# A change to a kernel

A Trainium2 kernel in raw Bass. Each change is traced through the code before it is run; then its result is given, and at the end why.

## The inputs

From the reference program:

~~~python
kernel_name = 'mk_hybrid_d1_jaxref_r4_a2e620'
~~~

The reference program's inputs, by name, type and shape:

~~~text
L0_attn_a_x: float32 [32, 512, 256]
L0_attn_a_causal_mask: bool [1, 1, 512, 512]
L0_attn_a_W_qkv: float32 [256, 768]
L0_attn_a_W_out: float32 [256, 256]
L0_attn_b_Wq: float32 [256, 256]
L0_attn_b_Wk: float32 [64, 256]
L0_attn_b_Wv: float32 [64, 256]
L0_attn_b_Wo: float32 [256, 256]
L0_attn_b_q_gain: float32 [16]
L0_attn_b_pair_mix: float32 [8, 2, 2]
L0_ffn_W1: float32 [1024, 256]
L0_ffn_b1: float32 [1024]
L0_ffn_W2: float32 [256, 1024]
L0_ffn_b2: float32 [256]
~~~

## The kernel

This version passes the check below. Parts that the changes do not touch are left out, as marked.

~~~python
from contextlib import ExitStack
import numpy as np
import concourse.bass as bass
from concourse import mybir
ALU = mybir.AluOpType
ACT = mybir.ActivationFunctionType
X = mybir.AxisListType.X
F32 = mybir.dt.float32
F32R = mybir.dt.float32r
BF16 = mybir.dt.bfloat16
P = 128
NSEQ, S, D = 32, 512, 256
NT = S // P
KB = D // P
H, HD = 16, 16
HB = H // KB
HV = HD + 1
VW = 2 * HD
FF = 4 * D
FB = FF // P
# ... lines 21 to 31 left out
UPS, DOWNS = 5, 4
ROOT_GUESS = 0x5F3759DF
SAFE_SCORE = 40.0
_WIDTHS = dict(ident=P, causal=P, heads=HB * HV, parity=2, qodd=P, qfirst=P,
# ... lines 36 to 41 left out
def constants():
# ... lines 43 to 48 left out
    head = np.repeat(np.arange(HB), HV)[None, :]
# ... lines 50 to 64 left out
def build(nc, x, w_qkv, w_out, w_b, wo_b, gain, mix, w1, b1, w2, b2, const, out):
    with ExitStack() as ctx:
        def sb(name, shape, dt=F32):
            return ctx.enter_context(nc.sbuf_tensor(name, shape, dt))
        def sem(name):
            return ctx.enter_context(nc.semaphore(name))
# ... lines 71 to 82 left out
        w1t = sb("w1t", [P, KB, FF], F32R)
        w2t = sb("w2t", [P, FB, D], F32R)
        b1c = sb("b1c", [P, FB])
# ... lines 86 to 96 left out
        class Norm:
            def __init__(self, n):
# ... lines 99 to 112 left out
                self.lo = sem(n + "lo_ready")
        at, ff = Norm("at_"), Norm("ff_")
        f_r = sb("f_r", [P, 2, S])
        f_hh = sb("f_hh", [P, 2, S], F32R)
# ... lines 117 to 126 left out
        a_state = sb("a_state", [P, NT - 1, KB, HB, VW])
# ... lines 128 to 150 left out
        Q = [ctx.enter_context(nc.psum_tensor(f"Q{n}", [P, S], F32)) for n in range(4)]
        HID = [ctx.enter_context(nc.psum_tensor(f"HID{n}", [P, S], F32)) for n in range(2)]
        Y = [ctx.enter_context(nc.psum_tensor(f"Y{n}", [P, S], F32)) for n in range(2)]
# ... lines 154 to 156 left out
        st_wb = st_b[:, 4 * D:4 * D + KB * NB]
        st_ffn = ((x2[:].rearrange("p t d -> p (t d)"), x3[:].rearrange("p t d -> p (t d)")),
                  (ff.xn[:].rearrange("p t d -> p (t d)"), f_r[:].rearrange("p b n -> p (b n)")))
        loaded_first, loaded, setup, rounded, abs_sums, setup_pe, thr_set, quantised, prepared, ones_set = (sem(n) for n in (
            "qkv_weights_loaded", "weights_loaded", "setup_steps", "weights_rounded", "abs_row_sums", "abs_sum_ready", "thresholds_ready",
            "quantise_steps", "weights_prepared", "constants_set"))
        pool_gate, dve_gate = sem("pool_gate"), sem("dve_gate")
# ... lines 164 to 176 stand in the diff
             "rotated", "sine_products", "cosine_products", "qk_normed", "stack_hi", "stack_lo", "qk_transposed", "qk_evacuated",
             "scores_for_max", "max_ready", "scores_even_groups", "scores_odd_groups", "exp_ready", "numerators",
             "numerators_evacuated", "numerators_turned", "denominators", "normalised",
# ... lines 180 to 185 stand in the diff
            return HID[(t, t + 1, t)[j] % 2]
        QK_ORDER = (2, 3, 0, 1)
        def table(name, t, lo, hi):
            return C[name].rearrange("p (t d) -> p t d", t=NT)[:, t, lo:hi].unsqueeze(1).broadcast_to([P, H + KVH, hi - lo])
        block = ctx.enter_context(nc.Block())
        N_LOADS = 10
        N_PREPARED = 9
# ... lines 193 to 221 left out
        def _(sp):
# ... lines 223 to 226 left out
            def load(a):
                if needed(a * NT):
                    sp.wait_ge(a_out, a * NT)
                src = x[a] if isinstance(a, int) else x[bass.ds(a, 1)].rearrange("o s d -> (o s) d")
                sp.dma_start(x0[:], src.rearrange("(t p) d -> p t d", p=P)).then_inc(x_in, 16)
# ... lines 232 to 234 left out
            for half in range(2):
                sp.dma_start(st_ffn[1][half].rearrange("p (k n) -> p k n", k=FB // 2),
# ... lines 237 to 242 left out
            sp.dma_start(b1c[:], b1).then_inc(loaded, 16)
# ... lines 244 to 266 left out
        def _(pe):
            pe.wait_ge(ones_set, 5)
            def sum_rows():
                pe.wait_ge(abs_sums, 4)
                for half in range(2):
                    mm = pe.matmul(Y[0][:, 0:2], ones_f[:], gsum[:, half::2], start=(half == 0), stop=(half == 1))
                mm.then_inc(setup_pe, 1)
            def three(dst, lhs, rhs, n, start=True, last=True, loose=False):
                mm = None
                for k in range(n):
                    (lh, ll), (rh, rl) = lhs(k), rhs(k)
                    for j, (a, b) in enumerate(((lh, rh), (lh, rl), (ll, rh))):
                        mm = pe.matmul(dst, a, b, start=(start and k == 0 and j == 0), stop=(last and k == n - 1 and j == 2),
                                       skip_group_check=loose)
                return mm
            def norm_half(n, turn, hf, bank):
                pe.wait_ge(n.normed, turn * NT + 2 * hf + 2)
                for k in range(KB):
                    for t in range(2):
                        mm = pe.transpose(bank[:, k * D + t * P:k * D + (t + 1) * P],
                                          n.xn[:, 2 * hf + t, k * P:(k + 1) * P], ident)
                mm.then_inc(n.turned, 1)
            def norm_transpose(n, turn, banks):
                for hf in range(2):
                    norm_half(n, turn, hf, banks[hf])
            def at_half(turn, hf, own, carry, b=None):
# ... lines 293 to 296 left out
                if hf:
                    pe.wait_ge(at.lo, turn * 2 + 1)
                elif own is not None:
                    pe.wait_ge(f_act, own * FB + 3)
                else:
                    pe.wait_ge(f_act, (carry + 1) * FB)
                norm_half(at, turn, hf, HID[0])
            def f_norm(turn):
# ... lines 305 to 325 stand in the diff
                pe.wait_ge(f_lo, turn * FB + fb + 1)
                if fb == 0:
                    if needed(turn * 2):
                        pe.wait_ge(f_out, turn * 2)
                    for j, y in enumerate(Y):
                        rows = slice(2 * BR * j, 2 * BR * j + 2 * BR)
                        pe.matmul(y[:], share[rows, :], b2r[rows].rearrange("p t n -> p (t n)"), start=True, stop=False,
                                  skip_group_check=True)
                for t in tiles:
                    for j, h in enumerate((f_hh, f_hl)):
                        mm = pe.matmul(Y[t // 2][:, (t % 2) * D:(t % 2 + 1) * D], h[:, fb % 2, t * P:(t + 1) * P],
                                       w2t[:, fb, :], start=False, stop=(fb == FB - 1 and j == 1), skip_group_check=True)
                if NT - 1 in tiles:
                    mm.then_inc(f_w2, 1)
            def f_unit(turn, k):
                if turn is not None:
                    if k + 1 < FB:
                        f_up(turn, k + 1)
# ... lines 344 to 347 left out
            def alone(own, carry, last):
                for k in range(FB - DOWNS):
                    carried(carry, k)
                if own is not None:
                    f_norm(own)
                    for k in range(-1, FB if last else DOWNS):
# ... lines 354 to 358 left out
            def norm_for_a(s):
                pe.wait_ge(a_sm, (s.a + 1) * 16)
                norm_transpose(at, first_turn(s.next_a), Q)
            def qk(a, j, b_done=None):
# ... lines 363 to 365 left out
                if j == 0:
                    pe.wait_ge(at.lo, first_turn(a) * 2 + 2)
                    if b_done is not None:
                        pe.wait_ge(b_ex, (b_done + 1) * 2 * NBL)
                if j >= 2:
                    pe.wait_ge(a_rq_s, a * 4 + j - 1)
                three(Q[j % 2][:], lambda k: (wqkv_h[:, k, m * P:(m + 1) * P], wqkv_l[:, k, m * P:(m + 1) * P]),
                      lambda k: (at.xh[:, k, :], at.xl[:, k, :]), KB).then_inc(a_qk, 1)
            def qkv(b, t, a_done):
                if b is None:
                    return
                if t == 0:
                    pe.wait_ge(at.lo, second_turn(b) * 2 + 2)
                    pe.wait_ge(a_sm, a_done * 16)
                if t >= 2:
                    pe.wait_ge(b_v_s, b * NT + t - 1)
                three(Q[t % 2][:, 0:NB],
                      lambda k: (at.xh[:, k, t * P:(t + 1) * P], at.xl[:, k, t * P:(t + 1) * P]),
                      lambda k: (wb_h[:, k, :], wb_l[:, k, :]), KB).then_inc(b_qkv, 1)
            def program(guarded):
                def phase1(s):
                    a, n, own, carry = s.a, first_turn(s.a), second_turn(s.c), first_turn(s.b)
# ... lines 388 to 394 stand in the diff
                        if own is not None:
                            f_norm(own)
                    def next_norm(half):
                        at_half(turn_b, half, own, carry)
                    def values(pair):
                        if pair == 0 and needed(b_done * NT):
                            pe.wait_ge(b_out, b_done * NT)
                            pe.wait_ge(b_yn, b_done * NT)
                        for half in range(2):
                            t = 2 * pair + half
                            mm = three(Q[2 + pair][:, half * D:(half + 1) * D],
# ... lines 406 to 408 left out
                        mm.then_inc(a_vp, 1)
                    def turn_keys(pair):
                        pe.wait_ge(a_v_s, a * 2 + pair + 1)
                        if pair == 0:
                            pe.wait_ge(a_ph, a * 4 + 2)
                        for ch in ((0, 1), (2,))[pair]:
                            for k in range(KB):
# ... lines 416 to 436 stand in the diff
                            pe.wait_ge(a_kt_s, (a + 1) * 2)
# ... lines 438 to 453 stand in the diff
                            if ch:
                                for j in range(4):
                                    k, e = divmod(j, 2)
                                    pe.matmul(Q[3][VW * j:VW * (j + 1), cols], a_state[:, ch - 1, k, 2 * r + e, :],
                                              a_qT[:, k, ch * P:(ch + 1) * P],
                                              start=(r == 0), stop=False, skip_group_check=True)
                            for j in range(4):
                                k, e = divmod(j, 2)
                                mm = pe.matmul(Q[3][VW * j:VW * (j + 1), cols], a_v[:, ch, k * HB + 2 * r + e, :],
                                               a_s[:, ch % 2, r, j * P:(j + 1) * P],
                                               start=(ch == 0 and r == 0), stop=True, skip_group_check=True)
                                if r == 3:
                                    mm.then_inc(a_o, 1)
                    def turn_numer(ch):
# ... lines 468 to 473 stand in the diff
                    def turn_y(ch):
                        pe.wait_ge(a_yn, a * NT + ch + 1)
                        for k in range(KB):
                            mm = pe.transpose(Q[2][:, k * P:(k + 1) * P], a_y[:, k * P:(k + 1) * P], ident)
                        mm.then_inc(a_t, 1)
                    def project(ch):
                        pe.wait_ge(a_l, a * NT + ch + 1)
                        three(Q[2][:, 0:D], lambda k: (a_yh[:, k, :], a_yl[:, k, :]),
                              lambda k: (wout_h[:, k, :], wout_l[:, k, :]), KB).then_inc(a_p, 1)
                    if a is None:
                        alone(own, carry, s.last)
                        if s.b is not None:
                            norm_for_b(s)
                            for t in range(NT):
                                qkv(s.b, t, NSEQ)
                        return
                    up(5)
                    up(6)
                    qk(a, 2)
                    values(0)
                    down(4)
                    values(1)
                    qk(a, 3)
                    up(7)
                    down(5)
                    turn_keys(0)
                    down(6)
# ... lines 501 to 536 stand in the diff
                    numer(3, 1)
                    project(2)
                    qkv(s.b, 0, a + 1)
                    turn_numer(3)
                    up(3)
                    up(4)
                    turn_y(3)
                    down(2)
                    project(3)
                    qkv(s.b, 1, a + 1)
                    qkv(s.b, 2, a + 1)
                    down(3)
                    qkv(s.b, 3, a + 1)
                def phase2(s):
                    b, n, own, carry = s.b, second_turn(s.b), first_turn(s.a), second_turn(s.c)
                    a_done = NSEQ if s.a is None else s.a + 1
                    turn_a = first_turn(s.next_a)
# ... lines 554 to 559 stand in the diff
                    def own_norm():
                        if own is not None:
                            f_norm(own)
                    def next_norm(half):
                        at_half(turn_a, half, own, carry, b)
                    def turn_qk(t, j):
                        if j == 0:
# ... lines 567 to 569 left out
                        elif t == 0:
                            if j == 0:
                                pe.wait_ge(a_out, a_done * NT)
                        elif t == 1:
                            pe.wait_ge(b_te, b * 12 + 3 - j)
                        elif own is not None:
                            pe.wait_ge(f_act, own * FB + t - 1 + j)
                        else:
                            pe.wait_ge(f_act, (carry + 1) * FB)
                        if t == 3 and j == 0:
                            pe.wait_ge(b_te, b * 12 + 9)
                        src = b_ks[:, t % 2] if j == 2 else b_qs[:, t % 2, 8 * j:8 * j + 8]
                        src = src.rearrange("p h s d -> p (h s d)")
                        for r in range(2 if j == 2 else REP):
                            mm = pe.transpose(turn_bank(t, j)[:, r * P:(r + 1) * P].bitcast(F32R),
                                              src[:, r * P:(r + 1) * P], ident_r[:])
                        mm.then_inc(b_t, 1)
# ... lines 587 to 589 left out
                    def for_max(bl, g2, nk):
# ... lines 591 to 593 left out
                        for gp in range(2):
                            for rp in range(2):
                                mm = pe.matmul(dst[:, 2 * gp + rp, :],
                                               b_qT[64 * g2:64 * g2 + 64, gp, bl, rp * P:(rp + 1) * P],
                                               keys(bl, g2, gp, nk), start=False, stop=True, skip_group_check=True)
                        mm.then_inc(b_mm, 1)
# ... lines 600 to 608 left out
                    def scores(bl):
                        j = b * NBL + bl
                        if bl % 2 == 0:
                            pe.wait_ge(b_te, b * 12 + 3 * (bl // 2) + 3)
                        if bl == 0:
                            pe.wait_ge(b_v_s, (b + 1) * NT)
                        if not guarded:
                            if bl:
                                pe.wait_ge(b_ex, j * 2 - 1)
                            mask(bl, 0)
                            if bl:
                                pe.wait_ge(b_ex, j * 2)
                            mask(bl, 1)
                            for gp in range(2):
                                for g2 in range(2):
                                    mm = score(bl, g2, gp)
                                    if gp:
                                        mm.then_inc(b_s[g2], 1)
                            return
                        for g2 in range(2):
                            if bl:
                                pe.wait_ge(b_ex, j * 2 - 1 + g2)
                            for_max(bl, g2, W if bl == 0 else P)
                            pe.wait_ge(b_mx, j * 2 + g2 + 1)
                            mask(bl, g2)
                            for gp in range(2):
                                score(bl, g2, gp)
                            for u in range(4):
                                mm = pe.matmul(Q[g2][:, u * P:(u + 1) * P],
                                               b_m[:, bl % 2, 4 * g2 + u:4 * g2 + u + 1].broadcast_to([P, P]),
                                               neg_ident[:], start=False, stop=True, skip_group_check=True)
                            mm.then_inc(b_s[g2], 1)
                    def numer(bl):
                        t, e = divmod(bl, 2)
                        if e == 0:
                            if t:
                                pe.wait_ge(b_ne, b * NT + t)
                            else:
                                pe.wait_ge(b_v_s, (b + 1) * NT)
                                pe.wait_ge(b_te, b * 12 + 5)
                            if t == 1:
                                pe.wait_ge(b_vm_s, (b + 1) * 32)
                        pe.wait_ge(b_ex, (b * NBL + bl + 1) * 2)
                        v = b_v[:, t] if e or t == 0 else b_vm[:, t]
                        for g in range(KVH):
                            gp, g2 = divmod(g, 2)
                            pe.matmul(Q[3][VW * g:VW * (g + 1), e * REP * W:(e + 1) * REP * W], v[:, g, :],
                                      b_p[:, e, g2, gp * REP * W:(gp + 1) * REP * W],
                                      start=(e == 0), stop=True, skip_group_check=True).then_inc(b_o, 1)
                    def turn_numer(t):
# ... lines 659 to 663 left out
                        for i in range(2):
                            for rp in range(2):
                                mm = pe.transpose(Q[2][:, (2 * i + rp) * P:(2 * i + rp + 1) * P],
                                                  b_nT[:, 2 * rp + i], ident)
                        mm.then_inc(b_nt, 1)
                    def turn_y(t):
                        pe.wait_ge(b_yn, b * NT + t + 1)
                        for i in range(2):
                            mm = pe.transpose(Q[2][:, i * P:(i + 1) * P], b_y[:, i * P:(i + 1) * P], ident)
                        mm.then_inc(b_t2, 1)
# ... lines 674 to 677 left out
                    if b is None:
                        alone(own, carry, False)
# ... lines 680 to 683 left out
                    up(5)
                    up(6)
                    down(4)
                    up(7)
                    down(5)
# ... lines 689 to 691 left out
                    scores(0)
                    down(6)
                    scores(1)
# ... lines 695 to 697 left out
                    down(7)
                    turn_qk(1, 2)
                    numer(0)
                    numer(1)
                    scores(2)
                    up(0)
                    turn_numer(0)
                    up(1)
                    scores(3)
                    turn_y(0)
                    numer(2)
                    down(0)
                    turn_qk(2, 0)
                    numer(3)
                    turn_qk(2, 1)
                    down(1)
# ... lines 714 to 716 left out
                    scores(4)
                    turn_numer(1)
                    up(2)
                    turn_y(1)
                    scores(5)
                    numer(4)
# ... lines 723 to 725 left out
                    numer(5)
                    next_norm(0)
                    scores(6)
                    turn_numer(2)
                    up(3)
                    scores(7)
                    numer(6)
                    turn_y(2)
                    next_norm(1)
                    numer(7)
                    project(2)
                    down(2)
# ... lines 738 to 742 left out
                    up(4)
                    down(3)
# ... lines 745 to 751 left out
        def _(act):
# ... lines 753 to 760 left out
            def norm_hi(n, turn, banks, halves=range(2)):
                for hf in halves:
                    act.wait_ge(n.turned, turn * 2 + hf + 1)
                    act.activation(n.xh[:, :, hf * D:(hf + 1) * D],
                                   banks[hf][:, :].rearrange("p (k n) -> p k n", k=KB), ACT.Copy).then_inc(n.hi, 1)
            def f_norm(turn):
# ... lines 767 to 779 stand in the diff
                        f_relu(carry, k)
                if own is not None:
                    f_norm(own)
                    for k in range(FB if last else UPS):
                        f_relu(own, k)
            def norm_for_b(s, banks, halves=range(2)):
                done = NSEQ if s.a is None else s.a + 1
                act.wait_ge(a_qk, done * 4)
                act.wait_ge(a_vp, done * 2)
                norm_hi(at, second_turn(s.b), banks, halves)
            def norm_for_a(s, banks, halves=range(2)):
                if s.b is not None:
                    act.wait_ge(b_qkv, (s.b + 1) * NT)
                else:
                    act.wait_ge(a_qk, (s.a + 1) * 4)
                    act.wait_ge(a_vp, (s.a + 1) * 2)
                norm_hi(at, first_turn(s.next_a), banks, halves)
# ... lines 797 to 805 left out
                    act.wait_ge(b_o, b * NBL * KVH)
                act.activation(b_v[:, t, :, 0:HD], Q[t % 2][:, QK:NB].rearrange("p (h j) -> p h j", h=KVH),
                               ACT.Copy).then_inc(b_v_s, 1)
            def program(guarded):
                def phase1(s):
                    a, own, carry = s.a, second_turn(s.c), first_turn(s.b)
# ... lines 812 to 818 stand in the diff
                    def next_norm(half):
                        if s.b is not None:
                            norm_for_b(s, AT_HID, (half,))
                    def values(pair):
                        act.wait_ge(a_vp, a * 2 + pair + 1)
                        if pair == 0 and needed(a * NT * 4):
                            act.wait_ge(a_o, a * NT * 4)
                        act.activation(a_v[:, 2 * pair:2 * pair + 2, :, 0:HD],
                                       Q[2 + pair][:, :].rearrange("p (t h j) -> p t h j", t=2, h=H), ACT.Copy).then_inc(a_v_s, 1)
                    def keys(pair):
                        act.wait_ge(a_kn, a * 2 + pair + 1)
                        if pair == 0 and needed(a * 3):
                            act.wait_ge(a_u, a * 3)
                        n = (2, 1)[pair]
                        act.activation(a_kt[:, 2 * pair:2 * pair + n, :],
                                       Q[2 + pair][:, 0:n * D].rearrange("p (t n) -> p t n", t=n), ACT.Copy).then_inc(a_kt_s, 1)
                    def qk_exp(j):
                        act.wait_ge(a_qk, a * 4 + j + 1)
                        if needed(a * 4 + j - 1):
                            act.wait_ge(a_ph, a * 4 + j - 1)
                        if j == 1 and s.b is not None:
                            act.wait_ge(b_nt, s.b * NT)
                        act.activation(a_eq[:, j % 2, :], Q[j % 2][:], ACT.Exp).then_inc(a_eq_s, 1)
                        act.activation(a_relu[:, j % 2, :], Q[j % 2][:], ACT.Relu).then_inc(a_rq_s, 1)
                    def evacuate_numer(ch):
                        act.wait_ge(a_o, (a * NT + ch + 1) * 4)
                        if needed(a * NT + ch):
                            act.wait_ge(a_nt, a * NT + ch)
                        act.activation(a_nT, Q[3][:, :].rearrange("p (r q) -> p r q", r=4), ACT.Copy).then_inc(a_ne, 1)
# ... lines 848 to 852 left out
                    if a is None:
                        alone(own, carry, s.last)
# ... lines 855 to 877 left out
                    next_norm(0)
                    y_hi(1)
                    evacuate_numer(2)
                    next_norm(1)
# ... lines 882 to 888 left out
                def phase2(s):
                    b, own, carry = s.b, first_turn(s.a), second_turn(s.c)
                    def relu(fb):
                        turn = own if fb < UPS else carry
                        if turn is not None:
                            f_relu(turn, fb)
# ... lines 895 to 897 left out
                    def next_norm(half):
                        if s.next_a is not None:
                            norm_for_a(s, AT_HID, (half,))
# ... lines 901 to 937 left out
                    if b is None:
                        alone(own, carry, False)
# ... lines 940 to 979 left out
                    next_norm(0)
# ... lines 981 to 984 left out
                    next_norm(1)
# ... lines 986 to 993 left out
        def _(dve):
# ... lines 995 to 1011 left out
            def prepare_rest():
# ... lines 1013 to 1025 left out
                for hi, lo, src in ((wout_h, wout_l, st_a[:, KB * 3 * D:KB * 4 * D].rearrange("p (k n) -> p k n", k=KB)),
                                    (wb_h, wb_l, st_wb.rearrange("p (k n) -> p k n", k=KB)), (wob_h, wob_l, mixed)):
                    dve.tensor_tensor(lo[:], src, hi[:], ALU.subtract).then_inc(prepared, 1)
# ... lines 1029 to 1037 left out
            def norm_stats(n, turn, src, tiles):
# ... lines 1039 to 1042 left out
                for t in tiles:
                    dve.bn_stats(n.st[:, t, :], src[:, t, :]).then_inc(n.bn, 1)
# ... lines 1045 to 1048 left out
            def norm_apply(n, turn, src):
# ... lines 1050 to 1052 left out
                for t in range(NT):
                    dve.tensor_scalar(n.xn[:, t, :], src[:, t, :], n.mv[:, t, 0:1], n.rstd[:, t:t + 1],
                                      ALU.subtract, ALU.mult).then_inc(n.normed, 1)
            def norm_lo(n, turn, banks, halves=range(2)):
                for hf in halves:
                    dve.wait_ge(n.hi, turn * 2 + hf + 1)
                    dve.tensor_tensor(n.xl[:, :, hf * D:(hf + 1) * D], banks[hf][:, :].rearrange("p (k n) -> p k n", k=KB),
                                      n.xh[:, :, hf * D:(hf + 1) * D], ALU.subtract).then_inc(n.lo, 1)
            def f_lo_part(turn, fb):
                if turn is not None:
                    dve.wait_ge(f_act, turn * FB + fb + 1)
                    if needed(turn * FB + fb - 1):
                        dve.wait_ge(f_w2, turn * FB + fb - 1)
                    dve.tensor_tensor(f_hl[:, fb % 2, :], f_r[:, fb % 2, :], f_hh[:, fb % 2, :], ALU.subtract).then_inc(f_lo, 1)
            def f_apply(turn, src):
                if turn is not None:
                    norm_apply(ff, turn, src)
            def f_norm_lo(turn):
                if turn is not None:
                    norm_lo(ff, turn, HID)
            def f_finish(turn, src, dst):
                if turn is not None:
                    dve.wait_ge(f_w2, (turn + 1) * FB)
                    for y in range(2):
                        dve.tensor_tensor(dst[:, 2 * y:2 * y + 2, :], Y[y][:, :].rearrange("p (t n) -> p t n", t=2),
                                          src[:, 2 * y:2 * y + 2, :], ALU.add).then_inc(f_out, 1)
# ... lines 1079 to 1092 left out
            def alone(own, src, carry, finish, stats, apply, lo, last):
                f_apply(own, src)
                for k in range(UPS, FB):
                    f_lo_part(carry, k)
                if carry is not None:
# ... lines 1098 to 1102 left out
                if own is not None:
                    for k in range(FB if last else UPS):
                        f_lo_part(own, k)
                if lo is not None:
                    lo()
            def program(guarded):
                def phase1(s):
                    a, own, carry = s.a, second_turn(s.c), first_turn(s.b)
                    turn_b = second_turn(s.b)
                    def low(fb):
                        f_lo_part(own if fb < UPS else carry, fb)
                    def own_apply():
                        f_apply(own, x3)
                    def own_norm_lo():
                        f_norm_lo(own)
# ... lines 1118 to 1120 left out
                    def next_apply():
                        if s.b is not None:
                            norm_apply(at, turn_b, x2)
                    def next_norm_lo(half):
                        if s.b is not None:
                            norm_lo(at, turn_b, AT_HID, (half,))
                    def phi(j):
                        dve.wait_ge(a_rq_s, a * 4 + j + 1)
                        if j == 0 and needed(a * NT * 4):
                            dve.wait_ge(a_o, a * NT * 4)
                        dst = (a_kT, a_qT)[j // 2][:, j % 2, :]
                        dve.scalar_tensor_tensor(out=dst, in0=a_eq[:, j % 2, :], scalar=1.0, in1=a_relu[:, j % 2, :],
                                                 op0=ALU.min, op1=ALU.add).then_inc(a_ph, 1)
                    def by_parity(m):
                        dve.wait_ge(a_ph, a * 4 + 2 + m + 1)
                        for e in range(2):
                            dve.tensor_scalar(a_qz[:, m, e, :], a_qT[:, m, :], C["parity"][:, e:e + 1], None,
                                              ALU.mult).then_inc(a_qz_s, 1)
                    def mask(ch, tiles=range(4)):
# ... lines 1140 to 1148 stand in the diff
                        if ch == 0 and needed(a * NT * 4):
# ... lines 1150 to 1156 stand in the diff
                        o = Q[2][:, :].rearrange("p (h j) -> p h j", h=H)
                        steps_before = a * 2 * NT + 2 * ch
                        dve.wait_ge(a_nt, a * NT + ch + 1)
                        dve.tensor_scalar(a_den[:, 0, :], o[:, :, HD], A_EPS, None, ALU.add).then_inc(a_dn, 1)
                        dve.wait_ge(a_dn, steps_before + 1)
                        dve.reciprocal(a_den[:, 1, :], a_den[:, 0, :]).then_inc(a_dn, 1)
                        dve.wait_ge(a_dn, steps_before + 2)
# ... lines 1164 to 1171 left out
                    def residual(ch):
                        dve.wait_ge(a_p, a * NT + ch + 1)
                        if ch == 0 and carry is not None:
                            dve.wait_ge(f_out, (carry + 1) * 2)
                        dve.tensor_tensor(x1[:, ch, :], Q[2][:, 0:D], x0[:, ch, :], ALU.add).then_inc(a_out, 1)
                    def f1_stats(ch):
                        dve.wait_ge(a_out, a * NT + ch + 1)
                        norm_stats(ff, first_turn(a), x1, [ch])
                    if a is None:
# ... lines 1181 to 1183 left out
                        else:
                            alone(own, x3, carry, lambda: finish_first(s), lambda: stats_for_b(s),
                                  lambda: norm_apply(at, turn_b, x2), lambda: norm_lo(at, turn_b, Q), False)
                        return
                    low(5)
                    phi(0)
                    low(6)
                    phi(1)
                    own_apply()
                    phi(2)
                    phi(3)
                    by_parity(0)
                    by_parity(1)
                    low(7)
                    state(0)
                    mask(0, (0, 1))
                    state(1)
                    own_norm_lo()
                    mask(0, (2, 3))
                    state(2)
                    finish_first(s)
                    mask(1, (0, 1))
                    next_stats()
                    normalise(0)
                    mask(1, (2, 3))
                    low(0)
                    y_lo(0)
                    next_apply()
                    low(1)
# ... lines 1213 to 1235 left out
                def phase2(s):
                    b, own, carry = s.b, first_turn(s.a), second_turn(s.c)
                    turn_a = first_turn(s.next_a)
                    def low(fb):
                        f_lo_part(own if fb < UPS else carry, fb)
                    def own_apply():
                        f_apply(own, x1)
                    def own_norm_lo():
                        f_norm_lo(own)
# ... lines 1245 to 1343 left out
                    def f2_stats(t):
                        dve.wait_ge(b_out, b * NT + t + 1)
                        norm_stats(ff, second_turn(b), x3, [t])
# ... lines 1347 to 1373 left out
                    own_norm_lo()
# ... lines 1375 to 1427 left out
        def _(pool):
# ... lines 1429 to 1431 left out
            pool.memset(a_v[:, :, :, HD:HV], 1.0)
            pool.memset(a_v[:, :, :, HV:VW], 0.0)
            pool.memset(a_state[:, :, :, :, HV:VW], 0.0).then_inc(ones_set, 1)
            pool.memset(b_v[:, :, :, HD:HV], 1.0)
            pool.memset(b_v[:, :, :, HV:VW], 0.0).then_inc(ones_set, 1)
            def quantise():
                pool.wait_ge(thr_set, 1)
                for j, dst in enumerate((w1t, w2t)):
                    flat = dst[:].rearrange("p k n -> p (k n)")
                    for half in range(2):
                        src, part, n = st_ffn[j][half], flat[:, half * 1024:(half + 1) * 1024], 3 * (2 * j + half)
                        pool.sem_inc(pool_gate)
                        pool.tensor_scalar(part, src, thr[:, j:j + 1], None, ALU.is_gt).then_inc(quantised, 1)
                        pool.wait_ge(quantised, n + 1)
                        pool.sem_inc(pool_gate)
                        pool.tensor_scalar(src, src, thr[:, 2 + j:3 + j], None, ALU.is_lt).then_inc(quantised, 1)
                        pool.wait_ge(quantised, n + 2)
                        pool.tensor_tensor(part, part, src, ALU.subtract).then_inc(quantised, 1)
            def root(tmp, chain, start, dst, ready):
# ... lines 1451 to 1461 left out
                last = pool.tensor_tensor(dst, y, u, ALU.mult)
# ... lines 1463 to 1470 left out
            def program(guarded):
# ... lines 1472 to 1476 left out
                def phase2(s):
# ... lines 1478 to 1487 left out
                    def own_rstd():
                        if s.a is not None:
                            norm_rstd(ff, first_turn(s.a))
# ... lines 1491 to 1493 left out
                    def second_rstd():
                        norm_rstd(ff, second_turn(b))
# ... lines 1496 to 1510 left out
def arrays_of(x, W_qkv, W_out, Wq, Wk, Wv, Wo, q_gain, pair_mix, W1, b1, W2, b2):
    wq = Wq.T.reshape(D, 2, 2, REP, HD).transpose(0, 1, 3, 2, 4).reshape(D, D)
    return {
# ... lines 1514 to 1521 left out
        "b1": b1.reshape(FB, P).T,
# ... lines 1523 to 1540 left out
~~~

## The check

Each version is built for the chip and then run in the instruction-level simulator with its race detector on. The run must end, and the outputs must be finite and agree with the reference within bounds. A version can fail by a data race, a semaphore race, a deadlock, NaN or inf, wrong values, a read of memory that it has not written, or a refusal by the build. The simulator fills memory that was never written with NaN and refuses most reads of bytes that still belong to an earlier tile.

## Change 1, to the kernel above

~~~diff
--- before.py
+++ after.py
@@ -164,13 +164,13 @@
         x_in, stored = sem("x_loaded"), sem("x_stored")
         f_h, f_rr, f_act, f_lo, f_w2, f_out = (sem(n) for n in (
             "f_hidden_ready", "f_relu_ready", "f_hi_ready", "f_lo_ready", "f_down_done", "f_added"))
-        (a_vp, a_v_s, a_kn, a_kt_s, a_qk, a_eq_s, a_rq_s, a_ph, a_qz_s, a_sc0, a_sc1, a_sm, a_u, a_st, a_o, a_ne, a_nt, a_dn,
+        (a_vp, a_v_s, a_kn, a_kt_s, a_qk, a_eq_s, a_rq_s, a_ph, a_qz_s, a_sc0, a_sc1, a_sc2, a_sc3, a_sm, a_u, a_st, a_o, a_ne, a_nt, a_dn,
          a_yn, a_t, a_h, a_l, a_p, a_out) = (sem("a_" + n) for n in (
              "v_projected", "v_ready", "k_turned", "k_ready", "qk_projected", "q_exp", "q_relu",
-             "phi_ready", "q_split_by_parity", "scores_even_rows", "scores_odd_rows", "scores_masked", "state_summed",
+             "phi_ready", "q_split_by_parity", "scores_rows_0", "scores_rows_1", "scores_rows_2", "scores_rows_3", "scores_masked", "state_summed",
              "state_ready", "numerators", "numerators_evacuated", "numerators_turned",
              "denominator_steps", "normalised", "y_transposed", "y_hi", "y_lo", "projected", "added"))
-        a_sc = (a_sc0, a_sc1)
+        a_sc = (a_sc0, a_sc1, a_sc2, a_sc3)
         (b_qkv, b_raw_s, b_sq_s, b_v_s, b_ss_s, b_ch, b_rs_s, b_vm_s, b_rot, b_ro, b_rc_s, b_qr_s, b_hi, b_lo, b_t, b_te, b_mm,
          b_mx, b_s0, b_s1, b_ex, b_o, b_ne, b_nt, b_dn, b_yn, b_t2, b_h2, b_l2, b_pp, b_out) = (sem("b_" + n) for n in (
              "projected", "raw_ready", "squares", "v_ready", "sums_of_squares", "rstd_steps", "rstd_ready", "straddling_v_ready",
@@ -180,6 +180,8 @@
              "y_transposed", "y_hi", "y_lo", "out_projected", "added"))
         b_s = (b_s0, b_s1)
         AT_HID = (HID[0], HID[0])
+        A_SCORES = (Q[3], Q[0], Q[1], HID[1])
+        ONE_HID, TWO_HID = (HID[0], HID[0]), (HID[0], HID[1])
         def turn_bank(t, j):
             if t < 2:
                 return (Q[2], Q[3], Q[2])[j]
@@ -305,21 +307,23 @@
                 if needed(turn * FB):
                     pe.wait_ge(f_act, turn * FB)
                 norm_transpose(ff, turn, HID)
-            def f_up(turn, fb, at_turn=None, blocks=range(KB)):
+            def f_up(turn, fb, at_turn=None, banks=TWO_HID):
                 if turn is None:
                     return
                 if fb == 0:
                     pe.wait_ge(ff.lo, turn * 2 + 2)
-                if fb == UPS - 1 and at_turn is not None:
+                if fb == (UPS - 2 if banks is ONE_HID else UPS - 1) and at_turn is not None:
                     pe.wait_ge(at.lo, at_turn * 2 + 2)
-                if fb >= 2:
+                if banks is ONE_HID:
+                    if fb:
+                        pe.wait_ge(f_act, turn * FB + fb)
+                elif fb >= 2:
                     pe.wait_ge(f_act, turn * FB + fb - 1)
-                for k in blocks:
+                for k in range(KB):
                     for j, src in enumerate((ff.xh, ff.xl)):
-                        mm = pe.matmul(HID[fb % 2][:], w1t[:, k, fb * P:(fb + 1) * P], src[:, k, :],
+                        mm = pe.matmul(banks[fb % 2][:], w1t[:, k, fb * P:(fb + 1) * P], src[:, k, :],
                                        start=(k == 0 and j == 0), stop=(k == KB - 1 and j == 1))
-                if KB - 1 in blocks:
-                    mm.then_inc(f_h, 1)
+                mm.then_inc(f_h, 1)
             def f_down(turn, fb, tiles=range(NT)):
                 if turn is None:
                     return
@@ -388,7 +392,7 @@
                     b_done = a - 1 if s.b is not None and a is not None else 0
                     turn_b = second_turn(s.b)
                     def up(fb):
-                        f_up(own if fb < UPS else carry, fb, turn_b)
+                        f_up(own if fb < UPS else carry, fb, turn_b, ONE_HID)
                     def down(fb):
                         f_down(own if fb < DOWNS else carry, fb)
                     def own_norm():
@@ -416,21 +420,26 @@
                                 mm = pe.transpose(Q[2 + pair][:, (ch % 2) * D + k * P:(ch % 2) * D + (k + 1) * P],
                                                   a_kT[:, k, ch * P:(ch + 1) * P], ident)
                         mm.then_inc(a_kn, 1)
-                    def scores(ch, pair):
-                        if ch == 0 and pair == 0:
+                    def scores(ch):
+                        if ch == 0:
                             pe.wait_ge(a_qz_s, (a + 1) * 4)
                             pe.wait_ge(a_ph, (a + 1) * 4)
+                            pe.wait_ge(a_kt_s, (a + 1) * 2)
+                            if own is not None:
+                                pe.wait_ge(ff.lo, own * 2 + 2)
+                            elif carry is not None:
+                                pe.wait_ge(f_act, carry * FB + UPS)
                         else:
-                            pe.wait_ge(a_sm, a * 16 + 4 * ch + 2 * pair)
+                            pe.wait_ge(a_sm, a * 16 + 4 * ch)
+                            pe.wait_ge(a_ne, a * NT + ch)
                         for k in range(KB):
-                            for n in range(2):
-                                r = 2 * pair + n
+                            for r in range(4):
                                 rows = slice(32 * r, 32 * r + 32)
-                                mm = pe.matmul(Q[n][:, k * 2 * P:(k + 1) * 2 * P].rearrange("p (e q) -> p e q", e=2),
+                                mm = pe.matmul(A_SCORES[r][:, k * 2 * P:(k + 1) * 2 * P].rearrange("p (e q) -> p e q", e=2),
                                                a_kT[rows, k, ch * P:(ch + 1) * P], a_qz[rows, k, :, ch * P:(ch + 1) * P],
                                                start=(k == 0), stop=(k == KB - 1), skip_group_check=True)
                                 if k == KB - 1:
-                                    mm.then_inc(a_sc[n], 1)
+                                    mm.then_inc(a_sc[r], 1)
                     def state(ch):
                         if ch == 0:
                             pe.wait_ge(a_v_s, (a + 1) * 2)
@@ -438,16 +447,11 @@
                         if ch:
                             pe.wait_ge(a_st, a * 3 + ch)
                         for k in range(KB):
-                            mm = pe.matmul(Q[3][:, k * HB * HV:(k + 1) * HB * HV].rearrange("p (h j) -> p h j", h=HB),
+                            mm = pe.matmul(Q[2][:, k * HB * HV:(k + 1) * HB * HV].rearrange("p (h j) -> p h j", h=HB),
                                            a_kt[:, ch, k * P:(k + 1) * P], a_v[:, ch, k * HB:(k + 1) * HB, 0:HV],
                                            start=(ch == 0 and k == 0), stop=True, skip_group_check=True)
                         mm.then_inc(a_u, 1)
                     def numer(ch, pair):
-                        if pair == 0:
-                            if ch:
-                                pe.wait_ge(a_ne, a * NT + ch)
-                            else:
-                                pe.wait_ge(a_st, (a + 1) * (NT - 1))
                         pe.wait_ge(a_sm, a * 16 + 4 * ch + 2 * pair + 2)
                         for r in (2 * pair, 2 * pair + 1):
                             cols = slice(r * P, (r + 1) * P)
@@ -468,6 +472,8 @@
                         pe.wait_ge(a_ne, a * NT + ch + 1)
                         if ch:
                             pe.wait_ge(a_out, a * NT + ch)
+                        else:
+                            pe.wait_ge(a_st, (a + 1) * (NT - 1))
                         for r in range(4):
                             mm = pe.transpose(Q[2][:, r * P:(r + 1) * P], a_nT[:, r], ident)
                         mm.then_inc(a_nt, 1)
@@ -501,36 +507,32 @@
                     turn_keys(1)
                     own_norm()
                     state(0)
-                    scores(0, 0)
                     state(1)
                     down(7)
-                    scores(0, 1)
+                    scores(0)
                     state(2)
                     up(0)
-                    scores(1, 0)
                     numer(0, 0)
                     numer(0, 1)
                     up(1)
                     turn_numer(0)
-                    scores(1, 1)
+                    scores(1)
                     up(2)
                     turn_y(0)
                     numer(1, 0)
-                    scores(2, 0)
                     project(0)
                     numer(1, 1)
                     down(0)
                     turn_numer(1)
-                    scores(2, 1)
+                    scores(2)
                     next_norm(0)
                     turn_y(1)
                     numer(2, 0)
                     numer(2, 1)
                     project(1)
-                    scores(3, 0)
                     down(1)
                     turn_numer(2)
-                    scores(3, 1)
+                    scores(3)
                     next_norm(1)
                     turn_y(2)
                     numer(3, 0)
@@ -554,6 +556,8 @@
                     def up(fb):
                         if fb in (2, 3) and own is not None:
                             pe.wait_ge(b_te, b * 12 + 3 * fb + 3)
+                        if fb == UPS and carry is not None:
+                            pe.wait_ge(a_sm, a_done * 16)
                         f_up(own if fb < UPS else carry, fb, turn_a)
                     def down(fb):
                         f_down(own if fb < DOWNS else carry, fb)
@@ -767,13 +771,13 @@
                 if needed(turn * FB):
                     act.wait_ge(f_h, turn * FB)
                 norm_hi(ff, turn, HID)
-            def f_relu(turn, fb):
+            def f_relu(turn, fb, banks=TWO_HID):
                 act.wait_ge(f_h, turn * FB + fb + 1)
                 if needed(turn * FB + fb - 1):
                     act.wait_ge(f_lo, turn * FB + fb - 1)
                     act.wait_ge(f_w2, turn * FB + fb - 1)
-                act.activation(f_r[:, fb % 2, :], HID[fb % 2][:], ACT.Relu, bias=b1c[:, fb:fb + 1]).then_inc(f_rr, 1)
-                act.activation(f_hh[:, fb % 2, :], HID[fb % 2][:], ACT.Relu, bias=b1c[:, fb:fb + 1]).then_inc(f_act, 1)
+                act.activation(f_r[:, fb % 2, :], banks[fb % 2][:], ACT.Relu, bias=b1c[:, fb:fb + 1]).then_inc(f_rr, 1)
+                act.activation(f_hh[:, fb % 2, :], banks[fb % 2][:], ACT.Relu, bias=b1c[:, fb:fb + 1]).then_inc(f_act, 1)
             def alone(own, carry, last):
                 if carry is not None:
                     for k in range(UPS, FB):
@@ -812,7 +816,7 @@
                     def relu(fb):
                         turn = own if fb < UPS else carry
                         if turn is not None:
-                            f_relu(turn, fb)
+                            f_relu(turn, fb, ONE_HID)
                     def own_norm():
                         if own is not None:
                             f_norm(own)
@@ -1140,9 +1144,9 @@
                         if tiles[0] == 0 and needed(a * NT + ch - 1):
                             dve.wait_ge(a_o, (a * NT + ch - 1) * 4)
                         for r in tiles:
-                            dve.wait_ge(a_sc[r % 2], a * 8 + 2 * ch + r // 2 + 1)
+                            dve.wait_ge(a_sc[r], a * NT + ch + 1)
                             dve.tensor_tensor(a_s[:, ch % 2, r, :].rearrange("p (h q) -> p h q", h=4),
-                                              Q[r % 2][:, :].rearrange("p (h q) -> p h q", h=4),
+                                              A_SCORES[r][:, :].rearrange("p (h q) -> p h q", h=4),
                                               causal.unsqueeze(1).broadcast_to([P, 4, P]), ALU.mult).then_inc(a_sm, 1)
                     def state(ch):
                         dve.wait_ge(a_u, a * 3 + ch + 1)
@@ -1150,7 +1154,7 @@
                             dve.wait_ge(a_o, a * NT * 4)
                         for k in range(KB):
                             mult = dve.tensor_tensor(a_state[:, ch, k, :, 0:HV],
-                                                     Q[3][:, k * HB * HV:(k + 1) * HB * HV].rearrange("p (h j) -> p h j", h=HB),
+                                                     Q[2][:, k * HB * HV:(k + 1) * HB * HV].rearrange("p (h j) -> p h j", h=HB),
                                                      C["heads"].rearrange("p (h j) -> p h j", h=HB), ALU.mult)
                         mult.then_inc(a_st, 1)
                     def normalise(ch):
~~~

### Trace

**Step 1. The diff, hunk by hunk.**
- Semaphores: `a_sc0..a_sc3` replace the pair; names and strings both grow by two.
- Banks: `A_SCORES = (Q[3], Q[0], Q[1], HID[1])`, plus `ONE_HID`, `TWO_HID`.
- PE `f_up`: gains `banks`, loses `blocks`; with `ONE_HID` every block uses HID[0] and every block but 0 waits `f_act >= turn*FB + fb`; the `at.lo` wait moves to fb 3.
- PE phase 1 `up` passes `ONE_HID`.
- PE `scores(ch)`: all four row groups at once, one bank each; new waits on `a_kt_s`, `ff.lo` or `f_act`, and `a_ne`.
- PE `state`: Q[3] becomes Q[2]. `numer` loses its `a_ne`/`a_st` waits. `turn_numer(0)` gains the `a_st` wait.
- PE phase 1 order: half-scores merged; `scores(0)` follows `state(1)` and `down(7)`.
- PE phase 2 `up(5)`: new `a_sm` wait.
- ACT `f_relu`: `banks`; phase 1 passes `ONE_HID`.
- DVE `mask`: waits `a_sc[r] >= a*NT+ch+1` and reads `A_SCORES[r]`. DVE `state` reads Q[2].
- The DVE phase 1 call order is not touched.

**Step 2. Semaphore counts for the scores.** Each `scores(ch)` increments `a_sc[r]` once, at `k == KB - 1`. For a=0 the values after ch 0..3 are 1, 2, 3, 4; for a=1, ch=0 the value is 5. `mask` waits for `a*4 + ch + 1`, giving 1, 4 and 5 for those trips. The counts agree. Two more semaphores still fit in the 256 on the core, of which some are reserved, as far as the printed names show.

**Step 3. Do row tiles still share a bank?** The four matmuls of one k take partitions 32r..32r+31, so they are four row tiles. They go to Q[3], Q[0], Q[1], HID[1], all different banks. The PSUM page of the Trainium skill warns only about different row tiles in one bank, so this is clean. For k=0 `start` clears the bank; k=1 has `start=False` on other columns, yet the k loop is not a contraction: it is `k * 2 * P` columns, and `start=(k == 0)` leaves clear bits there, so k=1 overwrites. Correct.

**Step 4. Q[3] shared by scores row 0 and numerators.** `numer(ch, 0)` waits `a_sm >= a*16 + 4*ch + 2`, so mask r=0 has read Q[3]. For ch=0, r=0 each j starts its own quadrant with `start=True`, clearing stale score bits; for ch>0 the `a_state` matmul has `start=(r == 0)`. Going back, `scores(ch)` waits `a_ne >= a*NT + ch`, after evacuation of ch-1. Closed both ways.

**Step 5. Q[2] for the state.** DVE reads it under `a_u`; PE's next `state` waits `a_st`; `turn_numer(0)` waits `a_st >= (a+1)*3` before writing Q[2]. Part of `state`'s ch 0 waits is left out; `keys(0)` reads Q[2] on ACT, and no guess is made at that line.

**Step 6. HID[1] leaving phase 1.** The last mask r=3 reads it. Phase 2's `up(5)` writes HID[1] and waits `a_sm >= a_done*16`. With `carry` None the first writer is `f_norm(own)`, gated through `normed`, `a_out`, the projections and hence every mask. Closed.

**Step 7. HID[0] alone for the up blocks.** `up(6)` waits for relu(5), which asks `f_w2 >= carry*8+4`, met by down(3) earlier. `up(7)` waits for relu(6), which needs down(4); PE issues down(4) before `up(7)`. `up(2)` now needs relu(1) before `turn_y(0)`; the ACT order between relu(1) and `y_hi(0)` is left out, so that place stays unjudged. `up(3)` waits `at.lo` after `next_norm(1)`, which protects HID[0].

**Step 8. HID[1] entering phase 1: can `scores(0)` get its waits?** PE issues `own_norm()`, `state(0)`, `state(1)`, `down(7)`, `scores(0)`. In `scores(0)`, when `own is not None`, stands `pe.wait_ge(ff.lo, own * 2 + 2)`. Who raises `ff.lo`? Only `norm_lo(ff, ...)` on DVE, through `f_norm_lo`, two increments per turn. For this turn that call is `own_norm_lo()`.

The DVE phase 1 order is printed: `low(7)`, `state(0)`, `mask(0, (0, 1))`, `state(1)`, `own_norm_lo()`, `mask(0, (2, 3))`, `state(2)`. So `mask(0, (0, 1))` comes before `own_norm_lo()`. Its first wait on scores is `a_sc[0] >= a*4 + 1`, and that increment comes only from `scores(0)` on PE.

Could earlier turns have filled `ff.lo`? Before this turn the count is `own*2`, two for each earlier turn, so `own*2+2` needs precisely this call. Could DVE run `own_norm_lo` past the mask? Its wait sits in one in-order stream, so no.

Before the change, PE issued `scores(0, 0)` after `state(0)` with waits only on `a_qz_s` and `a_ph` (besides what is unprinted elsewhere), so the first mask pair could proceed, and then `own_norm_lo`. The new wait closes a cycle: PE `scores(0)` waits for DVE `own_norm_lo`; DVE `mask(0,(0,1))`, ahead of it, waits for PE `scores(0)`.

**Step 9. When is it met?** In phase 1 `own = second_turn(s.c)`, `carry = first_turn(s.b)`. For the first sequences c is absent. With own and carry None there is no extra wait; with only carry the wait is `f_act >= carry*8+5`, already met by relus 0..4 of the previous phase 2. So those trips run through. On the first trip with a and c both present, which the steady pipeline must have with NSEQ=32, own is set. PE then passes `state(1)` (DVE `state(0)` gives `a_st`) and `down(7)` (`low(7)` precedes), and stops at `scores(0)`. DVE has finished `state(0)` and stops at the mask. ACT soon runs dry. The branch does not depend on `guarded` in any printed line.

**Step 10. Weighing.** The bank exchanges on Q[3] and HID[1], and Q[2] as far as printed, close on their semaphores, and the accumulate bits are handled. The unseen ACT order in Step 7 is only a possible stall. The cycle of Step 8 is certain on every schedule, since both orders and both waits are printed. No printed data race precedes it in the opening trips. The forecast is a deadlock between PE and DVE in the first phase 1 with a second feed-forward turn of its own.

Verdict before the run: it deadlocks (chance of passing: 3 in 100).

### Result

The version deadlocked.

~~~text
DeadlockException: Deadlock detected!
simulate(): machine quiescent with 39 timeline(s) still parked — deadlock:
  core 0 I-13572: parked on SemWait { wait: SyncWait { sync_type: semaphore, id: 145, ant_name: Some("a_scores_rows_0"), wait_mode: sem_ge_reg, wait_value: None, wait_reg: Some("DVE_tmp_13505") }, receive_overhead_ns: 7 }
  core 0 I-15842: parked on SemWait { wait: SyncWait { sync_type: semaphore, id: 101, ant_name: Some("at_mean_var_ready"), wait_mode: sem_ge_reg, wait_value: None, wait_reg: Some("Pool_tmp_15434") }, receive_overhead_ns: 8 }
  core 0 I-5701: parked on SemWait { wait: SyncWait { sync_type: semaphore, id: 115, ant_name: Some("ff_lo_ready"), wait_mode: sem_ge_reg, wait_value: None, wait_reg: Some("PE_tmp_5698") }, receive_overhead_ns: 29 }
[cut]
~~~

## Trying a fix

Step 8 found it: "ff_lo_ready" on PE is the wait for `own * 2 + 2` in `scores(0)`, and "a_scores_rows_0" on DVE is `mask(0, (0, 1))`, called ahead of `own_norm_lo()`. Calling `own_norm_lo()` first opens the cycle and keeps the wait that guards HID[1].

~~~diff
--- before.py
+++ after.py
@@ -1201,7 +1201,7 @@
                     low(7)
                     state(0)
+                    own_norm_lo()
                     mask(0, (0, 1))
                     state(1)
-                    own_norm_lo()
                     mask(0, (2, 3))
                     state(2)
~~~

`own_norm_lo()` needs only ff.hi, from transposes that PE issues before `state(0)`; then `scores(0)`, the mask and `state(1)` follow in turn. The trips without an own turn evidently ran through, so the merged score order is exercised. The risk is the left-out ACT order once own is set: `up(2)` needs relu(1) before `turn_y(0)`, and `up(4)` needs relu(3) before `turn_y(3)`. Both likely hold, but a second stall stays possible. Chance of passing: 76 in 100.

The patched version deadlocked.

~~~text
DeadlockException: Deadlock detected!
simulate(): machine quiescent with 18 timeline(s) still parked — deadlock:
  Core 0: ACT waits for PE, PE waits for ACT.
  The program has branches, so an instruction said to be still to come may never run.
  Core 0: ACT is stuck at I-9755 (EventSemaphore, just before kernel.py:856): a_y_transposed (Sem157) is 8 and must be >= 9. PE I-5777 (Matmult, kernel.py:483) would add 1, but comes 5 instructions after I-5771, where PE is stuck; 7 more instructions would add to it.
  Core 0: PE is stuck at I-5771 (Matmult, kernel.py:324): f_hi_ready (Sem132) is 17 and must be >= 18. ACT I-9663 (Activation, kernel.py:780) adds 1 on eac
~~~

### A second try, on top of the first

The first cycle is gone: `f_hi_ready` is at 17, so relu(0) of turn 2 ran after its norm. A second fault it hid now shows. PE is parked at `up(2)`, which under `ONE_HID` needs `f_act >= 2 * 8 + 2`, relu(1). ACT waits for `a_y_transposed >= 9`, sequence 2's `turn_y(0)`, which PE issues after `up(2)`. The relu that PE needs therefore lies behind ACT's wait; Step 7 left this place unjudged. The single bank makes that relu wait necessary, so the issue order must change. `up(2)` goes after `down(0)`: `turn_y(0)` and both `numer(1, ...)` calls are then out, and it still precedes `turn_numer(1)` and `next_norm(0)`. `up(4)` before `turn_y(3)` has the same shape, with relu(3), and moves behind `down(2)`. The message is cut after PE's line.

~~~diff
--- before.py
+++ after.py
@@ -518,5 +518,4 @@
                     turn_numer(0)
                     scores(1)
-                    up(2)
                     turn_y(0)
                     numer(1, 0)
@@ -524,4 +523,5 @@
                     numer(1, 1)
                     down(0)
+                    up(2)
                     turn_numer(1)
                     scores(2)
@@ -542,7 +542,7 @@
                     turn_numer(3)
                     up(3)
-                    up(4)
                     turn_y(3)
                     down(2)
+                    up(4)
                     project(3)
                     qkv(s.b, 1, a + 1)
~~~

At `up(2)` every PE step that ACT may need before relu(1) has been issued, whether `evacuate_numer(1)` stands before or after it. relu(2) needs `down(0)` anyway, and relu(4) needs `down(2)`, so neither move delays past an existing dependence. HID[0] stays ordered by `f_act` and `at.lo`. The remaining risk is ACT's left-out tail, were relu(3) to follow the evacuation of `qkv(s.b, 1, a + 1)`, or a race in later trips not yet reached. Chance of passing: 80 in 100.

The patched version passed the check.

The pass confirms both orders in the simulator (not run on a chip). The patch cures both cycles and keeps the new banks and waits. It gives up issuing `up(2)` ahead of `turn_y(0)` to `down(0)`, and `up(4)` ahead of `turn_y(3)` and `down(2)`. The `up(4)` move guesses at left-out ACT lines, and no run tested it alone. The first try's "Both likely hold" was such a guess too, and false for `up(2)`.

## Why change 1 failed

The first rule is the one in Step 8: neither in-order stream can pass its own wait. It comes from the code and the message. In the passing kernel the mask also came before `own_norm_lo()`, but `scores(0, 0)` used Q[0] and Q[1] and had no `ff.lo` wait.

The second fault has a rule of its own. Two alternating banks give an engine one block of slack, and one bank takes it away. Before the change `f_up` waited for `f_act >= turn * FB + fb - 1`, so `up(2)` needed only relu(0), which ACT could finish before `y_hi(0)`. With `ONE_HID` it waits for `turn * FB + fb`, so PE may not issue an up block ahead of work that ACT needs before the preceding relu.

The debugging page of the Trainium skill names unsatisfiable semaphore waits as a cause of hangs, so a chip would hang too (not run).

The trace in hindsight. Step 8 decided the first failure. Step 9's condition, own present, agrees with the code. The first message prints no register values, but the second stops in sequence 2 with turn 2 as its own, which fits that step.

Step 7 left the ACT order around `y_hi(0)` open, and Step 10 called it only a possible stall. The second run settles it: relu(1) stands behind `y_hi(0)`, so that place deadlocks once the first cycle is gone.

One statement in Step 5 is false: no part of the ch 0 waits of `state` is left out. The kernel prints `pe.wait_ge(a_kt_s, (a + 1) * 2)` directly after the `a_v_s` wait shown in the diff, so `state(0)` writes Q[2] only after `keys(0)` on ACT has read it. The verdict does not rest on this.

The bank exchanges in Steps 3, 4 and 6 stand in the patched version too, and its pass agrees with them in the simulator only.

To carry over. When a change adds a wait, such as one for the last reader of a bank that a matmul now shares, find the call that raises the semaphore and check that its engine does not queue it behind work that needs what follows the wait. When two alternating banks become one, repeat that check for each wait that now asks for one step more.
